# A change to a kernel

A Trainium2 kernel in raw Bass. Each change is traced through the code before it is run; then its result is given, and at the end why.

## The inputs

From the reference program:

~~~python
kernel_name = 'mk_gps_d2_gnn_r16_c5dbf4'
~~~

The reference program's inputs, by name, type and shape:

~~~text
x: float32 [625, 512]
src: int32 [20625]
dst: int32 [20625]
edge_attr_20: float32 [20625, 20]
edge_attr_4: float32 [20625, 4]
edge_weight: float32 [20625]
L0_gnn_W_l: float32 [512, 512]
L0_gnn_W_r: float32 [512, 512]
L0_gnn_b: float32 [512]
L0_mix_W_qkv: float32 [1536, 512]
L0_mix_W_proj: float32 [512, 512]
L0_mix_b_proj: float32 [512]
L0_ffn_r_w1: float32 [512, 128]
L0_ffn_r_b1: float32 [128]
L0_ffn_r_w2: float32 [128, 3]
L0_ffn_r_b2: float32 [3]
L0_ffn_wq0: float32 [512, 512]
L0_ffn_wk0: float32 [512, 512]
L0_ffn_wv0: float32 [512, 512]
L0_ffn_wo0: float32 [512, 512]
L0_ffn_wq1: float32 [512, 512]
L0_ffn_wk1: float32 [512, 256]
L0_ffn_wv1: float32 [512, 256]
L0_ffn_wo1: float32 [512, 512]
L0_ffn_wq2: float32 [512, 512]
L0_ffn_wk2: float32 [512, 64]
L0_ffn_wv2: float32 [512, 64]
L0_ffn_wo2: float32 [512, 512]
L1_gnn_w_in2f_s: float32 [128, 32]
L1_gnn_w_in2f_v: float32 [128, 32]
L1_gnn_W1: float32 [20, 32]
L1_gnn_b1: float32 [32]
L1_gnn_W2: float32 [32, 192]
L1_gnn_b2: float32 [192]
L1_gnn_w_f2o1_s: float32 [64, 128]
L1_gnn_w_f2o1_v: float32 [64, 128]
L1_gnn_w_f2o2_s: float32 [128, 128]
L1_gnn_w_f2o2_v: float32 [128, 128]
L1_mix_Wq: float32 [512, 512]
L1_mix_bq: float32 [512]
L1_mix_Wk: float32 [512, 512]
L1_mix_bk: float32 [512]
L1_mix_Wv: float32 [512, 512]
L1_mix_bv: float32 [512]
L1_mix_Wp: float32 [512, 512]
L1_mix_bp: float32 [512]
L1_ffn_positions: float32 [128, 512]
L1_ffn_scales: float32 [128]
L1_ffn_value_weight: float32 [128, 512, 512]
L1_ffn_out_W: float32 [512, 512]
L1_ffn_out_b: float32 [512]
~~~

## The kernel

This version passes the check below. Parts that the changes do not touch are left out, as marked.

~~~python
import concourse.bass as bass
import concourse.mybir as mybir
from contextlib import ExitStack
F32 = mybir.dt.float32
F32R = mybir.dt.float32r
BF16 = mybir.dt.bfloat16
F16 = mybir.dt.float16
I32 = mybir.dt.int32
ALU = mybir.AluOpType
ACT = mybir.ActivationFunctionType
AX = mybir.AxisListType
N = 625
D = 512
P = 125
T = N // P
K = D // 128
NT = 628
HN = NT // 2
E = 20625
ET = E // P
CH = 15
NCH = ET // CH
COUNT_CHUNKS = 2
COUNTS = -(-NCH // COUNT_CHUNKS)
COUNT_BANKS = 6
F_FIRST = 1
HALF = 313
FIELD = 4096.0
ROUND = 1.5 * 2.0 ** 35
CENTRE = FIELD / 2 - 1
GROUPS = 3
GT = 56
# ... lines 33 to 39 stand in the diff
EDGE_STEPS = 7
HOT_S = 3
R = 20
F = 32
# ... lines 44 to 61 left out
TILES = [(0, 1), (2, 3), (4,)]
CONTEXT = [("num", 0)]
for i in range(1, T):
    CONTEXT += [("num", i), ("ct", i - 1)]
# ... lines 66 to 72 stand in the diff
UNITS += [("mean", 0), ("hidden", 0), ("logits", 0)] + [(s, i) for s, n in (("xt1", T), ("q1", K), ("k1", K), ("v1", 3)) for i in range(n)]
ITEMS = HEADS * T
# ... lines 75 to 86 left out
UNITS += [(s, i) for s, n in (("xt2", T), ("hn", 2), ("q2", 3), ("k2", 3), ("qT2", T), ("v2", 3), ("kv2", 1)) for i in range(n)]
UNITS += [(s + "2", i) for s, i in CONTEXT] + [("proj2", i) for i in range(3)]
UNITS += [("os1", 0), ("ov1", 0), ("ov1", 1), ("ov1", 2), ("o2", 0), ("o2", 1), ("o2", 2)]
UNITS += [(s, i) for s, n in (("length", 1), ("xt3", T), ("dist", 1), ("outT", T), ("final", 3)) for i in range(n)]
# ... lines 91 to 103 stand in the diff
def splits(unit):
    return sum(u[0] in SPLIT for u in UNITS[:NUMBER[unit] + 1])
# ... lines 106 to 113 left out
def build(nc, A, out):
    with ExitStack() as ctx:
        def sb(name, shape, dt, scope=ctx):
            return scope.enter_context(nc.sbuf_tensor(name, shape, dt))
        def sem(name):
            return ctx.enter_context(nc.semaphore(name))
        X = sb("X", [P, T, D], F32)
        XN = sb("XN", [P, T, D], F32)
        XTh = sb("XTh", [128, K, NT], F32R)
        XTl = sb("XTl", [128, K, NT], F32R)
        with ExitStack() as s:
# ... lines 125 to 127 left out
            factor = sb("factor", [P, GROUPS * GT, 4], F32, s)
            b1c = sb("b1c", [GROUPS * F, 1], F32, s)
            W1d = sb("W1d", [GROUPS * R, GROUPS * F], F32, s)
            W2d = sb("W2d", [GROUPS * F + 1, GROUPS * 128], F32, s)
# ... lines 132 to 138 stand in the diff
        with ExitStack() as s:
            sb("below_gat", [128, 3, K, D], F32, s)
            gatW = sb("gatW", [P, 3, CH, 128], F32, s)
        Wraw, Wh, Wl = ([None, None] for _ in range(3))
        for i in (1, 0):
            Wraw[i], Wh[i], Wl[i] = sb(f"Wraw{i}", [128, K, D], F32), sb(f"Wh{i}", [128, K, D], F32R), sb(f"Wl{i}", [128, K, D], F32R)
        rows = sb("rows", [P, 4, D], F32)
# ... lines 146 to 151 left out
        rdeg = sb("rdeg", [P, T], F32)
# ... lines 153 to 173 left out
        dstI = sb("dstI", [P, ET], I32)
        iota16 = sb("iota16", [P, NT], F16)
        PS = ctx.enter_context(nc.psum_tensor("PS", [128, 8, 512], F32))
        with ExitStack() as area:
# ... lines 178 to 197 stand in the diff
                VAh = sb("VAh", [P, T, PAIRS, VW], F32R, s)
                VAl = sb("VAl", [P, T, PAIRS, VW], F32R, s)
            with ExitStack() as s:
                XWh = sb("XWh", [P, T, D], F32R, s)
                XWl = sb("XWl", [P, T, D], F32R, s)
# ... lines 203 to 205 left out
                sig = sb("sig", [P, T, D], F32, s)
# ... lines 207 to 212 left out
        with ExitStack() as s:
            OTh = sb("OTh", [128, K, NT], F32R, s)
            OTl = sb("OTl", [128, K, NT], F32R, s)
# ... lines 216 to 287 left out
        rows_loaded = sem("rows_loaded")
        w_loaded = [sem(f"w_loaded{i}") for i in range(2)]
        w_split = sem("w_split")
        w_rounded = sem("w_rounded")
# ... lines 292 to 295 left out
        drained_v = sem("drained_v")
# ... lines 297 to 305 left out
        copied = sem("copied")
        added = sem("added")
        at_upper = sem("at_upper")
        at_ready = sem("at_ready")
        at_final = sem("at_final")
        raised = sem("raised")
        lowered = sem("lowered")
        sig_ready = sem("sig_ready")
# ... lines 314 to 327 left out
        f_inputs = sem("f_inputs")
        radial_loaded = [sem(f"radial_loaded{i}") for i in range(2)]
        f_first = sem("f_first")
        f_abs = sem("f_abs")
        f_exp = sem("f_exp")
        f_ln = sem("f_ln")
        f_relu = sem("f_relu")
        f_padded = sem("f_padded")
        f_hidden = sem("f_hidden")
        f_upper = sem("f_upper")
        f_lower = sem("f_lower")
        f_second = sem("f_second")
        f_scaled = sem("f_scaled")
        f_stored = [sem(f"f_stored{i}") for i in range(2)]
# ... lines 342 to 386 left out
        v_product = sem("v_product")
# ... lines 388 to 395 stand in the diff
            body(0, 0, 0)
# ... lines 397 to 432 left out
        def wait_drained(eng, unit):
            eng.wait_ge(drained_s if unit[0] in BY_SCALAR else drained_v, drains(unit))
        def move_rows(eng, dst, src, done):
            for r in ROW_PARTS:
                eng.dma_start(dst[r], src[r]).then_inc(done, 16)
# ... lines 438 to 441 left out
        def _(sp):
# ... lines 443 to 456 left out
            for i, n in ((2, "L1_mix_bq"), (3, "L1_mix_bk")):
                move_rows(sp, rows[:, i, :], A[n].rearrange("(a d) -> a d", a=1).to_broadcast([P, D]), rows_loaded)
            def load_weight(w):
                name = name_of(w)
                if name[:2] == "F_":
# ... lines 462 to 468 stand in the diff
                sp.dma_start(W1d[g * R:(g + 1) * R, g * F:(g + 1) * F], A["W1"]).then_inc(f_consts, 16)
                sp.dma_start(b1c[g * F:(g + 1) * F, :], A["b1"].rearrange("(p a) -> p a", a=1)).then_inc(f_consts, 16)
                sp.dma_start(W2d[g * F:(g + 1) * F, g * 128:(g + 1) * 128], A["W2"]).then_inc(f_consts, 16)
                sp.dma_start(W2d[GROUPS * F:GROUPS * F + 1, g * 128:(g + 1) * 128], A["b2"].rearrange("(a d) -> a d", a=1)).then_inc(f_consts, 16)
            move_rows(sp, cut[:], A["cut"], f_consts)
# ... lines 474 to 485 stand in the diff
                    for i, n in ((0, "L1_mix_bv"), (1, "L1_mix_bp")):
                        move_rows(sp, rows[:, i, :], A[n].rearrange("(a d) -> a d", a=1).to_broadcast([P, D]), rows2_loaded)
# ... lines 488 to 494 stand in the diff
                load_weight(w)
            sp.wait_ge(filled, NUMBER[("kv2", 0)] + 1)
            for i in range(2):
                sp.wait_ge(f_stored[i], LANDED * FPAIRS)
# ... lines 499 to 502 left out
            def v_load(m, parity):
                src = A["values"][bass.ds(2 * m, 2)].rearrange("a (p k) e -> p a k e", k=K)
                sp.dma_start(RAW[:, parity], src).then_inc(v_loaded[parity], 16)
            sp.wait_ge(w_split, WEIGHT["out_W"])
            sp.wait_ge(filled, NUMBER[("proj2", 2)] + 1)
# ... lines 508 to 517 left out
            sp.dma_start(scales[:], A["scales"].rearrange("(a b n) -> a b n", a=1, b=1).to_broadcast([P, 1, ANCHORS])).then_inc(anchors_loaded, 16)
# ... lines 519 to 529 left out
            sp.wait_ge(stored, LANDED * len(TILES))
        @block.gpsimd
        def _(pool):
# ... lines 533 to 540 left out
            g.iota(iotaI[:], pattern=[[1, NT]], base=0, channel_multiplier=0).then_inc(consts_zeroed, 1)
            pool.wait_ge(consts_zeroed, 2)
            g.affine_select(out=ident[:], in_=ident[:], compare_op=ALU.not_equal, fill=1.0, base=0,
                            pattern=[[-1, 128]], channel_multiplier=1).then_inc(consts_ready, 1)
# ... lines 545 to 554 stand in the diff
            g.tensor_copy(W2h[:], W2d[:]).then_inc(f_inputs, 1)
            g.tensor_tensor(factor[:, :, 0:4:3], cut[:].unsqueeze(2).to_broadcast([P, GROUPS * GT, 2]),
                            scalarY[:].unsqueeze(2).to_broadcast([P, GROUPS * GT, 2]), ALU.mult)
            g.tensor_scalar(factor[:, :, 1], cut[:], IS3, 1.0, ALU.mult, ALU.mult)
            g.tensor_copy(factor[:, :, 2], cut[:]).then_inc(f_inputs, 1)
            pool.wait_ge(f_inputs, 2)
            g.tensor_tensor(W2l[:], W2d[:], W2h[:].bitcast(F32), ALU.subtract).then_inc(f_inputs, 1)
            pool.wait_ge(hot_ready, NCH)
            split_weight(0)
            pool.wait_ge(f_padded, 1)
            for n in range(FSTEPS):
                pool.wait_ge(f_upper, n + 1)
# ... lines 567 to 577 stand in the diff
                    for m, tiles in enumerate(TILES):
                        j = slice(tiles[0], tiles[-1] + 1)
                        pool.wait_ge(sig_ready, m + 1)
                        g.tensor_tensor(XN[:, j], XN[:, j], sig[:, j], ALU.mult).then_inc(silu_step, 1)
                        pool.wait_ge(silu_step, m + 1)
                        g.tensor_tensor(X[:, j], X[:, j], XN[:, j], ALU.add).then_inc(x_silu, 1)
# ... lines 584 to 586 left out
            for i in range(ITEMS):
                pool.wait_ge(rinv_ready, i + 1)
                g.tensor_scalar(prob[:, i % 4, 0:N], prob[:, i % 4, 0:N], rinv[:, i:i + 1], 1.0,
                                ALU.mult, ALU.mult).then_inc(prob_ready, 1)
# ... lines 591 to 593 left out
            g.tensor_tensor(INs[:, :, 1], INr[:], INs[:, :, 0].bitcast(F32), ALU.subtract).then_inc(in_split, 1)
            split_weight(WEIGHT["L1_k"])
            pool.wait_ge(xn_ready, 3 * T)
            pool.wait_ge(rows2_loaded, 2 * LANDED)
            g.tensor_tensor(X[:], X[:], rows[:, 1:2, :].to_broadcast([P, T, D]), ALU.add).then_inc(x_bias2, 1)
            def gather(t):
                c, u = t // CH, t % CH
                if u == 0:
                    if c == 2:
                        pool.wait_ge(filled, NUMBER[("v2", 2)] + 1)
# ... lines 604 to 630 left out
            g.tensor_scalar(anchorm[:], anchors[:], -2.0, 1.0, ALU.mult, ALU.mult).then_inc(anchors_step, 1)
# ... lines 632 to 634 left out
            g.tensor_tensor(anchorl[:], anchorm[:], anchorh[:].bitcast(F32), ALU.subtract).then_inc(anchors_step, 1)
            def operand_lowers(m, parity, _):
                for j in range(OPERANDS):
                    pool.wait_ge(op_upper, OPERANDS * m + j + 1)
                    g.tensor_tensor(OPl[:, j], operand_source(j, parity), OPh[:, j].bitcast(F32), ALU.subtract).then_inc(op_lower, 1)
                if before(m, 1):
                    pool.wait_ge(xn_ready, 4 * T)
                    pool.wait_ge(rows3_loaded, LANDED)
                    g.tensor_tensor(X[:], X[:], rows[:, 2:3, :].to_broadcast([P, T, D]), ALU.add).then_inc(x_bias3, 1)
# ... lines 644 to 646 left out
        def _(act):
# ... lines 648 to 651 left out
            def upper(unit, dst, src, scale=1.0):
                a.activation(dst, src, ACT.Copy, scale=scale).then_inc(upper_ready, 1)
# ... lines 654 to 663 stand in the diff
                    wait_filled(u)
                    upper(u, XTh[:, :, tile_columns(j)], slot(u)[:, 0, 0:K * P].rearrange("p (k n) -> p k n", k=K))
# ... lines 666 to 668 left out
            def softplus(j):
                for i in range(2):
# ... lines 671 to 677 left out
                    a.activation(soft[:, i], z, ACT.Abs, bias=b1c[:, 0:1]).then_inc(f_abs, 1)
                    a.activation(hidden_h[:, n], z, ACT.Relu, bias=b1c[:, 0:1]).then_inc(f_relu, 1)
                    if j < FPAIRS - 1:
                        radial_load(act, n + 2, i)
                for i in range(2):
                    act.wait_ge(f_abs, 2 * j + i + 1)
                    a.activation(soft[:, i], soft[:, i], ACT.Exp, scale=-1.0).then_inc(f_exp, 1)
                for i in range(2):
                    act.wait_ge(f_exp, 2 * j + i + 1)
                    act.wait_ge(f_relu, 2 * j + i + 1)
                    a.activation(soft[:, i], soft[:, i], ACT.Ln, scale=0.5, bias=halfc[0:GROUPS * F, 0:1]).then_inc(f_ln, 1)
            for c in range(NCH):
                m = c // COUNT_CHUNKS
                if c == count_end(m):
                    for s in range(T):
                        n = T * m + s
                        act.wait_ge(counted, T * c + s + 1)
                        if m >= 2:
                            act.wait_ge(added, n - T + 1)
                        f = count_fields(m, s)
                        a.activation(f[:, 0, :], PS[0:P, count_bank(n), 0:HALF], ACT.Identity, bias=roundc[:, 1:2]).then_inc(copied, 1)
                        act.wait_ge(copied, n + 1)
                        a.activation(f[:, 1, :], f[:, 0, :], ACT.Identity, bias=roundc[:, 0:1]).then_inc(raised, 1)
                if c == NCH - 2:
                    weight_upper(0)
# ... lines 703 to 732 stand in the diff
                n_full[0] += 1
                act.wait_ge(value_ready, n_full[0])
                upper(unit, dst, src)
# ... lines 736 to 744 left out
            def context_upper(stage, dst):
                for j in range(T):
# ... lines 747 to 754 stand in the diff
                              lambda b: b[0:P, 0:len(tiles) * D].rearrange("p (t d) -> p t d", d=D))
            weight_upper(5)
            for m, tiles in enumerate(TILES):
                u = ("v0", m)
                wait_filled(u)
                if m == 0:
                    wait_filled(("agg", 2))
# ... lines 762 to 779 left out
            for part, n in ATTENTION:
# ... lines 781 to 793 left out
                if part == "probT":
                    turned = n
# ... lines 796 to 893 left out
        def _(dve):
            v = nc.vector
            step = [0]
            def link(ins):
                step[0] += 1
                ins.then_inc(vector_step, 1)
                dve.wait_ge(vector_step, step[0])
# ... lines 901 to 916 left out
            def wait_filled(unit):
                dve.wait_ge(filled, NUMBER[unit] + 1)
            def rest(unit, dst, value, upper_part, units=1):
                dve.wait_ge(upper_ready, splits(unit))
                v.tensor_tensor(dst, value, upper_part.bitcast(F32), ALU.subtract).then_inc(drained_v, units)
# ... lines 922 to 951 left out
            for c in range(NCH):
# ... lines 953 to 959 left out
                if c == count_end(m):
                    for s in range(T):
# ... lines 962 to 964 left out
                        if m == 0:
                            v.tensor_scalar(f[:, 1, :], f[:, 1, :], ROUND, None, ALU.subtract).then_inc(lowered, 1)
                            dve.wait_ge(lowered, n + 1)
                            v.tensor_tensor(f[:, 0, :], f[:, 0, :], f[:, 1, :], ALU.subtract).then_inc(added, 1)
                        else:
                            v.scalar_tensor_tensor(out=f[:, 0, :], in0=f[:, 1, :], scalar=ROUND, in1=f[:, 0, :],
                                                   op0=ALU.subtract, op1=ALU.subtract).then_inc(lowered, 1)
                            dve.wait_ge(added, n - T + 1)
# ... lines 973 to 975 left out
                            v.tensor_tensor(AT[:, s, 0, :], AT[:, s, 0, :], f[:, 0, :], ALU.subtract).then_inc(added, 1)
# ... lines 977 to 981 left out
                        v.tensor_tensor(hidden_h[:, n], hidden_h[:, n], soft[:, i], ALU.add).then_inc(f_hidden, 1)
# ... lines 983 to 1030 stand in the diff
                if len(valued) >= 3:
                    wait_drained(dve, valued[-3])
                valued.append(unit)
                return full[:, (len(valued) - 1) % 3]
            def value(unit, write, finish):
                buf = buffer_for(unit)
                wait_filled(unit)
# ... lines 1038 to 1041 left out
            def flush():
                while pend:
                    pend.pop(0)()
            def relu(unit, dst, up, rows_, cols, width):
                def view(buf):
                    return buf[0:rows_, 0:cols * width].rearrange("p (c n) -> p c n", c=cols)
                value(unit, lambda buf: v.tensor_scalar(view(buf), slot(unit)[0:rows_, 0:cols, 0:width], 0.0, DH ** -0.5,
                                                        ALU.max, ALU.add).then_inc(value_ready, 1),
# ... lines 1050 to 1055 stand in the diff
            flush()
            for m, tiles in enumerate(TILES):
                u, j = ("v0", m), slice(tiles[0], tiles[-1] + 1)
# ... lines 1059 to 1062 left out
            def blocks_rest(stage, kvh, kvl, zeroed):
# ... lines 1064 to 1074 left out
                ins.then_inc(drained_v, 1)
# ... lines 1076 to 1137 left out
                u, j = ("v1", m), slice(tiles[0], tiles[-1] + 1)
# ... lines 1139 to 1141 left out
            for i in range(ITEMS + LAG + 2):
# ... lines 1143 to 1153 left out
                _, head, turned = attention_steps(i - 1)
# ... lines 1155 to 1164 left out
                u, j = ("proj1", m), slice(tiles[0], tiles[-1] + 1)
# ... lines 1166 to 1404 left out
            for m, tiles in enumerate(TILES):
                u, j = ("final", m), slice(tiles[0], tiles[-1] + 1)
                wait_filled(u)
                v.tensor_tensor(X[:, j], slot(u)[0:P, 0:len(tiles), :], X[:, j], ALU.add).then_inc(drained_v, 1)
        @block.tensor
# ... lines 1410 to 1418 stand in the diff
                mm(dst, lh, rl, start=False, stop=False, skip_group_check=resumed)
                return mm(dst, ll, rh, start=False, stop=stop, skip_group_check=resumed)
            def finish(ins):
                ins.then_inc(filled, 1)
            def transposes(stage, xn_count, src=XN, interleaved=False):
                for j in range(T):
                    u = (stage, j)
                    begin(u)
                    if xn_count is not None:
                        pe.wait_ge(xn_ready, xn_count + j + 1)
                    for k in range(K):
# ... lines 1430 to 1436 stand in the diff
                    pe.wait_ge(w_split, w + 1)
                for i, t in enumerate(tiles):
                    if turned:
                        wait_drained(pe, (turned, t))
# ... lines 1441 to 1451 stand in the diff
                    begin(u)
                    if f == 0:
                        pe.wait_ge(w_split, w + 1)
                    c = slice(f * 128, (f + 1) * 128)
# ... lines 1456 to 1462 stand in the diff
            transposes("xt0", 0)
            wait_drained(pe, ("xt0", T - 1))
            def first_layer(j):
                for i in range(2):
                    n = 2 * j + i
                    pe.wait_ge(radial_loaded[i], 16 * (j + 1))
                    if j > 0:
                        pe.wait_ge(f_abs, n - 1)
                        pe.wait_ge(f_relu, n - 1)
                    mm(PS[0:GROUPS * F, 6 + i, 0:FT * P], W1d[:], radial[:, i], start=True, stop=True).then_inc(f_first, 1)
            for c in range(NCH):
                m, parity = c // COUNT_CHUNKS, c % 2
                pe.wait_ge(hot_ready, c + 1)
                for s in range(T):
                    n = T * m + s
                    if c == m * COUNT_CHUNKS and n >= COUNT_BANKS:
                        pe.wait_ge(copied, n - COUNT_BANKS + 1)
# ... lines 1480 to 1483 left out
                if c == F_FIRST:
# ... lines 1485 to 1504 stand in the diff
            for j in range(T):
                for s in range(T):
# ... lines 1507 to 1513 stand in the diff
                begin(u)
                for i, t in enumerate(tiles):
# ... lines 1516 to 1526 stand in the diff
                wait_drained(pe, ("k" + n, 2))
                wait_drained(pe, ("v" + n, 2))
                pe.wait_ge(v_padded, 1 if n == "0" else 2)
                for r in range(PAIRS):
                    c, i = slice(r * 128, (r + 1) * 128), r % 2 * VW
                    for t in range(T):
                        ins = product(slot(u)[:, r // 2, i:i + VW], (kh[:, t, c], kl[:, t, c]), (vh[:, t, r], vl[:, t, r]), t == 0, t == T - 1)
                finish(ins)
                bh, bl = kv
# ... lines 1536 to 1542 stand in the diff
                        if t == 0:
# ... lines 1544 to 1570 left out
            wait_drained(pe, ("hidden", 0))
# ... lines 1572 to 1580 stand in the diff
                    item = n
                    u, r, o = ("score", item), item // T // 2, 64 * (item // T % 2)
                    begin(u)
                    if item == 0:
                        wait_drained(pe, ("k1", K - 1))
# ... lines 1586 to 1602 left out
                if part == "probT":
                    turned = n
                    u = ("probT", turned)
                    begin(u)
                    pe.wait_ge(prob_ready, turned + 1)
                    for t in range(T):
                        dst = slot(u)[0:P, t // 4, (t % 4) * P:(t % 4 + 1) * P]
# ... lines 1610 to 1616 stand in the diff
                begin(u)
# ... lines 1618 to 1658 left out
            for m, tiles in enumerate(TILES):
# ... lines 1660 to 1664 left out
                for i, t in enumerate(tiles):
                    for c in range(4):
                        left, w = (os1T[:], out2_s) if c == 0 else (ov1T[:, c - 1], out2_v)
# ... lines 1668 to 1686 left out
            def duo_products(m, parity, _):
# ... lines 1688 to 1693 left out
                def added(n):
# ... lines 1695 to 1746 left out
def kernel(**inputs):
# ... lines 1748 to 1794 left out
    A = {n: nc.dram_tensor("in_" + n, x.shape, mb.dt.from_np(x.dtype), kind="ExternalInput").ap() for n, x in arrays.items()}
# ... lines 1796 to 1799 left out
~~~

## The check

Each version is built for the chip and then run in the instruction-level simulator with its race detector on. The run must end, and the outputs must be finite and agree with the reference within bounds. A version can fail by a data race, a semaphore race, a deadlock, NaN or inf, wrong values, a read of memory that it has not written, or a refusal by the build. The simulator fills memory that was never written with NaN and refuses most reads of bytes that still belong to an earlier tile.

## Change 1, to the kernel above

~~~diff
--- before.py
+++ after.py
@@ -33,7 +33,7 @@
 FT = 4
 FSTEPS = GT // FT
 FPAIRS = FSTEPS // 2
-SPLIT_AFTER = FPAIRS // 2
+HALVES = 2 * FSTEPS
 ROW_PARTS = (slice(0, 112), slice(112, P))
 LANDED = 16 * len(ROW_PARTS)
 F_CONSTS = 16 * 4 * GROUPS + 2 * LANDED
@@ -66,7 +66,7 @@
 CONTEXT += [("ct", T - 1)]
 CONTEXT_AND_ROWS = CONTEXT[:-1] + [("proj", 0)] + CONTEXT[-1:] + [("proj", 1), ("proj", 2)]
 UNITS = [(s, i) for s, n in (
-    ("xt0", T), ("xwl", 3), ("deg", 1), ("agg", 3), ("xwr", 3), ("q0", K), ("k0", 3), ("v0", 3), ("kv0", 1))
+    ("xt0", T), ("xwl", 3), ("deg", 1), ("agg", 3), ("q0", K), ("xwr", 3), ("k0", 3), ("v0", 3), ("kv0", 1))
     for i in range(n)]
 UNITS += [(s + "0", i) for s, i in CONTEXT_AND_ROWS]
 LAG = 2
@@ -91,13 +91,33 @@
 BY_SCALAR = {"score", "ov1"}
 SPLIT = {"xt0", "xwl", "q0", "k0", "v0", "kv0", "ct0", "xt1", "q1", "k1", "v1", "probT", "attn",
          "xt2", "k2", "v2", "qT2", "kv2", "ct2", "xt3", "outT"}
-WEIGHTS = [("L0_gnn_W_l", ("xwl", 2)), ("L0_gnn_W_r", ("xwr", 2)), ("L0_q", ("q0", K - 1)),
+WEIGHTS = [("L0_gnn_W_l", ("xwl", 2)), ("L0_q", ("q0", K - 1)), ("L0_gnn_W_r", ("xwr", 2)),
            ("L0_k", ("k0", 2)), ("L0_v", ("v0", 2)), ("L0_proj", ("proj0", 2)),
            ("F_q", ("q1", K - 1)), ("F_k", ("k1", K - 1)), ("F_v", ("v1", 2)), ("F_o", ("proj1", 2)),
            ("L1_q", ("q2", 2)), ("L1_k", ("k2", 2)), ("L1_v", ("v2", 2)), ("L1_p", ("proj2", 2)),
            ("out_W", ("final", 2))]
 NUMBER = {u: n for n, u in enumerate(UNITS)}
 WEIGHT = {n: i for i, (n, _) in enumerate(WEIGHTS)}
+SIDE = (0, 0, 1, 0, 1, 0, 0, 1, 0, 1, 0, 1, 0, 1, 0)
+LOADS = [SIDE[:w + 1].count(SIDE[w]) for w in range(len(WEIGHTS))]
+SHARER = [max((e for e in range(w) if SIDE[e] == SIDE[w]), default=None) for w in range(len(WEIGHTS))]
+BESIDE_FILTERS = [("xwl", t) for t in range(T)] + [("deg", t) for t in range(T)] + [("agg", t) for t in range(T)]
+HALVES_AFTER = (2, 4, 6, 9, 11, 12, 13, 14, 15, 16, 19, 22, 25, 28, 28)
+SLOT = {u: n % 4 for n, u in enumerate(UNITS)}
+for n in range(NUMBER[("xwl", 0)], NUMBER[("agg", 2)] + 1):
+    SLOT[UNITS[n]] = 3 - (n - NUMBER[("xwl", 0)]) % 2
+SLOT_USER = {u: max((e for e in range(n) if SLOT[UNITS[e]] == SLOT[u]), default=None) for n, u in enumerate(UNITS)}
+def unit_ending(stage, t):
+    if stage == "deg":
+        return ("deg", 0) if t == T - 1 else None
+    for m, tiles in enumerate(TILES):
+        if t == tiles[-1]:
+            return stage, m
+    return None
+def halves_beside(n):
+    return range(HALVES_AFTER[n - 1] if n else 0, HALVES_AFTER[n])
+def steps_freed(n):
+    return [h // 2 + 2 for h in halves_beside(n) if h % 2 and h // 2 + 2 < FSTEPS]
 def drains(unit):
     mine = unit[0] in BY_SCALAR
     return sum((u[0] in BY_SCALAR) == mine for u in UNITS[:NUMBER[unit] + 1])
@@ -132,7 +152,9 @@
             W2h = sb("W2h", [GROUPS * F + 1, GROUPS * 128], F32R, s)
             W2l = sb("W2l", [GROUPS * F + 1, GROUPS * 128], F32R, s)
             soft = sb("soft", [GROUPS * F, 2, FT * P], F32, s)
-            fields_b = sb("fields_b", [P, T - 2, 2, HALF], F32, s)
+            with ExitStack() as early:
+                fields_b = sb("fields_b", [P, T - 2, 2, HALF], F32, early)
+            hTh = sb("hTh", [GROUPS * F + 1, 2, FT * P], F32R, s)
         with ExitStack() as s:
             RAW = sb("RAW", [128, 2, 2, K, D], F32, s)
             TS = sb("TS", [128, 4, 2, D], F32, s)
@@ -178,20 +200,20 @@
             with ExitStack() as s:
                 hotS = sb("hotS", [P, 2, CH, N + 1], BF16, s)
                 hotD = sb("hotD", [P, 2, CH, HALF + 1], BF16, s)
-                srcI = sb("srcI", [P, ET], I32, s)
-                dstF = sb("dstF", [P, ET], F32, s)
-                dstHigh = sb("dstHigh", [P, ET], F32, s)
                 dstMod = sb("dstMod", [P, ET], F32, s)
                 dstWeight = sb("dstWeight", [P, ET], F32, s)
                 with ExitStack() as early:
                     iotaI = sb("iotaI", [P, NT], I32, early)
+                    srcI = sb("srcI", [P, ET], I32, early)
+                    dstF = sb("dstF", [P, ET], F32, early)
+                    dstHigh = sb("dstHigh", [P, ET], F32, early)
                 fields_a = sb("fields_a", [P, 2, 2, HALF], F32, s)
                 AT = sb("AT", [P, T, 2, HALF], F32, s)
                 hidden_h = sb("hidden_h", [GROUPS * F, FSTEPS, FT * P], F32, s)
             ATh = sb("ATh", [P, T, NT], F32R, area)
             ATl = sb("ATl", [P, T, NT], F32R, area)
             with ExitStack() as s:
-                hTh = sb("hTh", [GROUPS * F + 1, 2, FT * P], F32R, s)
+                sb("below_hT", [P, 2 * T * D], F32, s)
                 hTl = sb("hTl", [GROUPS * F + 1, 2, FT * P], F32R, s)
                 filt = sb("filt", [P, 2, FT, GROUPS * 128], F32, s)
             with ExitStack() as s:
@@ -388,8 +410,7 @@
         v_added = sem("v_added")
         stored = sem("stored")
         def slot(unit):
-            s = 2 * (NUMBER[unit] % 4)
-            return PS[:, s:s + 2, :]
+            return PS[:, 2 * SLOT[unit]:2 * SLOT[unit] + 2, :]
         def name_of(w):
             return WEIGHTS[w][0]
         def for_chunks(eng, body):
@@ -462,7 +483,7 @@
                     src = A["ffn"][bass.ds(option, 1), "qkvo".index(name[2])].rearrange("a (k p) n -> p (a k) n", p=128)
                 else:
                     src = A[name].rearrange("(k p) n -> p k n", p=128)
-                sp.dma_start(Wraw[w % 2][:], src).then_inc(w_loaded[w % 2], 16)
+                sp.dma_start(Wraw[SIDE[w]][:], src).then_inc(w_loaded[SIDE[w]], 16)
             load_weight(0)
             sp.wait_ge(f_zeroed, 2)
             for g in range(GROUPS):
@@ -474,12 +495,14 @@
             move_rows(sp, scalarY[:], A["scalar_y"], f_consts)
             for i in range(2):
                 radial_load(sp, i, i)
+            sp.wait_ge(w_split, SHARER[1] + 1)
+            load_weight(1)
             for n in range(FSTEPS):
                 i, g = n % 2, GROUPS * FT
                 sp.wait_ge(f_scaled, 2 * n + 2)
                 move_rows(sp, filters[:, n * g:(n + 1) * g, :], filt[:, i].rearrange("p s (g f) -> p (s g) f", f=128), f_stored[i])
-            load_weight(1)
-            for w in range(2, WEIGHT["out_W"]):
+            load_weight(2)
+            for w in range(3, WEIGHT["out_W"]):
                 if name_of(w) == "L1_k":
                     wait_drained(sp, ("proj1", 2))
                     sp.dma_start(INr[:], A["w_in"].rearrange("(k p) n -> p k n", p=128)).then_inc(in_loaded, 16)
@@ -488,7 +511,7 @@
                 if name_of(w) == "L1_p":
                     wait_drained(sp, ("hn", 1))
                     move_rows(sp, nodes.rearrange("(j p) f -> p j f", p=P), hnode[:], nodes_stored)
-                sp.wait_ge(w_split, w - 1)
+                sp.wait_ge(w_split, SHARER[w] + 1)
                 if name_of(w) == "F_q":
                     sp.wait_ge(chosen, 1)
                     option = sp.value_load(choice[0:1, 0:1], min_val=0, max_val=2)
@@ -545,10 +568,10 @@
             g.tensor_copy(iota16[:], iotaI[:]).then_inc(consts_ready, 1)
             def split_weight(w):
                 if w == WEIGHT["out_W"]:
-                    pool.wait_ge(w_loaded[w % 2], 16 * (w // 2 + 1))
-                    g.tensor_copy(Wh[w % 2][:], Wraw[w % 2][:]).then_inc(w_rounded, 1)
+                    pool.wait_ge(w_loaded[SIDE[w]], 16 * LOADS[w])
+                    g.tensor_copy(Wh[SIDE[w]][:], Wraw[SIDE[w]][:]).then_inc(w_rounded, 1)
                 pool.wait_ge(w_rounded, w + 1)
-                g.tensor_tensor(Wl[w % 2][:], Wraw[w % 2][:], Wh[w % 2][:].bitcast(F32), ALU.subtract).then_inc(w_split, 1)
+                g.tensor_tensor(Wl[SIDE[w]][:], Wraw[SIDE[w]][:], Wh[SIDE[w]][:].bitcast(F32), ALU.subtract).then_inc(w_split, 1)
             g.memset(W1d[:], 0.0).then_inc(f_zeroed, 1)
             g.memset(W2d[:], 0.0).then_inc(f_zeroed, 1)
             pool.wait_ge(f_consts, F_CONSTS)
@@ -567,11 +590,10 @@
                 if n >= 2:
                     pool.wait_ge(f_second, 2 * n - 2)
                 g.tensor_tensor(hTl[0:GROUPS * F, n % 2], hidden_h[:, n], hTh[0:GROUPS * F, n % 2].bitcast(F32), ALU.subtract).then_inc(f_lower, 1)
+            split_weight(1)
             pool.wait_ge(xn_ready, T)
             pool.wait_ge(rows_loaded, 4 * LANDED)
             g.tensor_tensor(X[:], X[:], rows[:, 1:2, :].to_broadcast([P, T, D]), ALU.add).then_inc(x_bias, 1)
-            pool.wait_ge(f_scaled, 2 * FSTEPS)
-            split_weight(1)
             for w in range(2, WEIGHT["F_v"] + 1):
                 if w == 4:
                     pool.wait_ge(x_bias, 1)
@@ -654,10 +676,10 @@
             def wait_filled(unit):
                 act.wait_ge(filled, NUMBER[unit] + 1)
             def weight_upper(w):
-                act.wait_ge(w_loaded[w % 2], 16 * (w // 2 + 1))
-                if w >= 2:
-                    wait_filled(WEIGHTS[w - 2][1])
-                a.activation(Wh[w % 2][:], Wraw[w % 2][:], ACT.Copy).then_inc(w_rounded, 1)
+                act.wait_ge(w_loaded[SIDE[w]], 16 * LOADS[w])
+                if SHARER[w] is not None:
+                    wait_filled(WEIGHTS[SHARER[w]][1])
+                a.activation(Wh[SIDE[w]][:], Wraw[SIDE[w]][:], ACT.Copy).then_inc(w_rounded, 1)
             def transposed_upper(stage):
                 for j in range(T):
                     u = (stage, j)
@@ -703,30 +725,26 @@
                 if pair_behind(c) is not None:
                     softplus(pair_behind(c))
             act.wait_ge(f_padded, 1)
-            for n in range(FSTEPS):
+            def hidden_upper(n):
                 act.wait_ge(f_hidden, n + 1)
                 if n >= 2:
                     act.wait_ge(f_second, 2 * n - 2)
                 a.activation(hTh[0:GROUPS * F, n % 2], hidden_h[:, n], ACT.Copy).then_inc(f_upper, 1)
-                if n == SPLIT_AFTER:
+            hidden_upper(0)
+            hidden_upper(1)
+            for n, (stage, t) in enumerate(BESIDE_FILTERS):
+                u = unit_ending(stage, t)
+                if stage == "xwl" and u:
+                    tiles = TILES[u[1]]
+                    wait_filled(u)
+                    upper(u, XWh[:, tiles[0]:tiles[-1] + 1], slot(u)[0:P, 0:len(tiles), :])
+                for step in steps_freed(n):
+                    hidden_upper(step)
+                if n == 1:
                     act.wait_ge(at_final, 1)
                     a.activation(ATh[:, :, 0:2 * HALF], AT[:].rearrange("p t h n -> p t (h n)"), ACT.Copy).then_inc(at_upper, 1)
-            for m, tiles in enumerate(TILES):
-                u = ("xwl", m)
-                if m == 0:
-                    act.wait_ge(f_scaled, 2 * FSTEPS)
+                if (stage, t) == ("deg", 0):
                     weight_upper(1)
-                    for i in range(2):
-                        act.wait_ge(f_stored[i], LANDED * FPAIRS)
-                wait_filled(u)
-                upper(u, XWh[:, tiles[0]:tiles[-1] + 1], slot(u)[0:P, 0:len(tiles), :])
-            weight_upper(2)
-            for m, tiles in enumerate(TILES):
-                j = slice(tiles[0], tiles[-1] + 1)
-                if m == 2:
-                    weight_upper(3)
-                wait_drained(act, ("xwr", m))
-                a.activation(sig[:, j], XN[:, j], ACT.Sigmoid).then_inc(sig_ready, 1)
             n_full = [0]
             def upper_of_full(unit, dst, view, buf=full):
                 src = view(buf[:, n_full[0] % 3])
@@ -747,8 +765,18 @@
                     u = ("ct" + stage, j)
                     wait_filled(u)
                     upper(u, dst[:, :, tile_columns(j)], slot(u)[:, 0, 0:K * P].rearrange("p (k n) -> p k n", k=K))
+            for i in range(2):
+                act.wait_ge(f_stored[i], LANDED * FPAIRS)
             for f in range(K):
                 upper_of_full(("q0", f), QTh[:, f], lambda b: b[:, 0:NT])
+                if f == 0:
+                    act.wait_ge(f_scaled, HALVES)
+                    weight_upper(2)
+            weight_upper(3)
+            for m, tiles in enumerate(TILES):
+                j = slice(tiles[0], tiles[-1] + 1)
+                wait_drained(act, ("xwr", m))
+                a.activation(sig[:, j], XN[:, j], ACT.Sigmoid).then_inc(sig_ready, 1)
             weight_upper(4)
             for m, tiles in enumerate(TILES):
                 upper_of_full(("k0", m), KEh[:, tiles[0]:tiles[-1] + 1],
@@ -983,48 +1011,49 @@
             dve.wait_ge(counted, T * NCH)
             v.memset(hTh[GROUPS * F:GROUPS * F + 1].bitcast(F32), 1.0)
             v.memset(hTl[GROUPS * F:GROUPS * F + 1].bitcast(F32), 0.0).then_inc(f_padded, 1)
-            dve.wait_ge(added, T * COUNTS)
-            v.tensor_scalar(AT[:, :, 0, :], AT[:, :, 0, :], CENTRE * COUNTS, None, ALU.add)
-            link(v.tensor_scalar(AT[:, :, 1, :], AT[:, :, 1, :], 1.0 / FIELD, None, ALU.mult))
-            v.memset(ATh[:, :, N + 1:NT].bitcast(F32), 0.0).then_inc(at_final, 1)
             dve.wait_ge(f_inputs, 3)
-            for n in range(FSTEPS):
-                i = n % 2
-                if n >= 2:
-                    dve.wait_ge(f_stored[i], LANDED * (n // 2))
-                for h in range(2):
-                    dve.wait_ge(f_second, 2 * n + h + 1)
-                    r = factor[:, (2 * n + h) * 2 * GROUPS:(2 * n + h + 1) * 2 * GROUPS, :].rearrange("p (s g) k -> p s (g k)", s=2)
-                    v.tensor_tensor(filt[:, i, 2 * h:2 * h + 2].rearrange("p s (m f) -> p s m f", f=F),
-                                    PS[0:P, 2 * h:2 * h + 2, 0:GROUPS * 128].rearrange("p s (m f) -> p s m f", f=F),
-                                    r.unsqueeze(3).to_broadcast([P, 2, 4 * GROUPS, F]), ALU.mult).then_inc(f_scaled, 1)
-            dve.wait_ge(at_upper, 1)
-            v.tensor_tensor(ATl[:, :, 0:2 * HALF], AT[:].rearrange("p t h n -> p t (h n)"),
-                            ATh[:, :, 0:2 * HALF].bitcast(F32), ALU.subtract).then_inc(at_ready, 1)
-            for m, tiles in enumerate(TILES):
-                u, j = ("xwl", m), slice(tiles[0], tiles[-1] + 1)
-                if m == 0:
-                    dve.wait_ge(at_ready, 1)
-                rest(u, XWl[:, j], slot(u)[0:P, 0:len(tiles), :], XWh[:, j])
-            u = ("deg", 0)
-            wait_filled(u)
-            link(v.tensor_scalar(rdeg[:], slot(u)[0:P, 0, 0:2 * T].rearrange("p (t c) -> p t c", c=2)[:, :, 0], 1.0, None, ALU.max))
-            v.reciprocal(rdeg[:], rdeg[:]).then_inc(drained_v, 1)
-            for m, tiles in enumerate(TILES):
-                u = ("agg", m)
-                wait_filled(u)
-                if m == 0:
-                    wait_drained(dve, ("deg", 0))
-                    dve.wait_ge(rows_loaded, 4 * LANDED)
-                for i, t in enumerate(tiles):
-                    ins = v.scalar_tensor_tensor(out=XN[:, t], in0=slot(u)[0:P, i, :], scalar=rdeg[:, t:t + 1],
-                                                 in1=rows[:, 0], op0=ALU.mult, op1=ALU.add)
-                ins.then_inc(drained_v, 1)
-            for m, tiles in enumerate(TILES):
-                u, j = ("xwr", m), slice(tiles[0], tiles[-1] + 1)
-                wait_filled(u)
-                wait_drained(dve, ("agg", m))
-                v.tensor_tensor(XN[:, j], slot(u)[0:P, 0:len(tiles), :], XN[:, j], ALU.add).then_inc(drained_v, 1)
+            def scale_half(q):
+                n, h = q // 2, q % 2
+                if n >= 2 and h == 0:
+                    dve.wait_ge(f_stored[n % 2], LANDED * (n // 2))
+                dve.wait_ge(f_second, q + 1)
+                r = factor[:, q * 2 * GROUPS:(q + 1) * 2 * GROUPS, :].rearrange("p (s g) k -> p s (g k)", s=2)
+                v.tensor_tensor(filt[:, n % 2, 2 * h:2 * h + 2].rearrange("p s (m f) -> p s m f", f=F),
+                                PS[0:P, 2 * h:2 * h + 2, 0:GROUPS * 128].rearrange("p s (m f) -> p s m f", f=F),
+                                r.unsqueeze(3).to_broadcast([P, 2, 4 * GROUPS, F]), ALU.mult).then_inc(f_scaled, 1)
+            for n, (stage, t) in enumerate(BESIDE_FILTERS):
+                u = unit_ending(stage, t)
+                if stage == "xwl" and u:
+                    tiles = TILES[u[1]]
+                    j = slice(tiles[0], tiles[-1] + 1)
+                    rest(u, XWl[:, j], slot(u)[0:P, 0:len(tiles), :], XWh[:, j])
+                if stage == "deg" and u:
+                    wait_filled(u)
+                    link(v.tensor_scalar(rdeg[:], slot(u)[0:P, 0, 0:2 * T].rearrange("p (t c) -> p t c", c=2)[:, :, 0], 1.0, None, ALU.max))
+                    v.reciprocal(rdeg[:], rdeg[:]).then_inc(drained_v, 1)
+                if stage == "agg" and u:
+                    tiles = TILES[u[1]]
+                    wait_filled(u)
+                    if u[1] == 0:
+                        wait_drained(dve, ("deg", 0))
+                        dve.wait_ge(rows_loaded, 4 * LANDED)
+                    for i, tile in enumerate(tiles):
+                        ins = v.scalar_tensor_tensor(out=XN[:, tile], in0=slot(u)[0:P, i, :], scalar=rdeg[:, tile:tile + 1],
+                                                     in1=rows[:, 0], op0=ALU.mult, op1=ALU.add)
+                    ins.then_inc(drained_v, 1)
+                for q in halves_beside(n):
+                    scale_half(q)
+                if n == 0:
+                    dve.wait_ge(added, T * COUNTS)
+                    v.tensor_scalar(AT[:, :, 0, :], AT[:, :, 0, :], CENTRE * COUNTS, None, ALU.add)
+                    link(v.tensor_scalar(AT[:, :, 1, :], AT[:, :, 1, :], 1.0 / FIELD, None, ALU.mult))
+                    v.memset(ATh[:, :, N + 1:NT].bitcast(F32), 0.0).then_inc(at_final, 1)
+                if n == 2:
+                    dve.wait_ge(at_upper, 1)
+                    v.tensor_tensor(ATl[:, :, 0:2 * HALF], AT[:].rearrange("p t h n -> p t (h n)"),
+                                    ATh[:, :, 0:2 * HALF].bitcast(F32), ALU.subtract).then_inc(at_ready, 1)
+            for i in range(2):
+                dve.wait_ge(f_stored[i], LANDED * FPAIRS)
             pend = []
             valued = []
             def buffer_for(unit):
@@ -1050,6 +1079,12 @@
                       lambda buf: rest(unit, dst, view(buf), up))
             for f in range(K):
                 relu(("q0", f), halves(QTl[:, f]), halves(QTh[:, f]), 128, 2, HN)
+            flush()
+            for m, tiles in enumerate(TILES):
+                u, j = ("xwr", m), slice(tiles[0], tiles[-1] + 1)
+                wait_filled(u)
+                wait_drained(dve, ("agg", m))
+                v.tensor_tensor(XN[:, j], slot(u)[0:P, 0:len(tiles), :], XN[:, j], ALU.add).then_inc(drained_v, 1)
             for m, tiles in enumerate(TILES):
                 j = slice(tiles[0], tiles[-1] + 1)
                 relu(("k0", m), KEl[:, j], KEh[:, j], P, len(tiles), D)
@@ -1410,9 +1445,8 @@
         def _(pe):
             mm = nc.tensor.matmul
             def begin(unit):
-                n = NUMBER[unit]
-                if n >= 4:
-                    wait_drained(pe, UNITS[n - 4])
+                if SLOT_USER[unit] is not None:
+                    wait_drained(pe, UNITS[SLOT_USER[unit]])
             def product(dst, left, right, start, stop, resumed=False):
                 (lh, ll), (rh, rl) = left, right
                 mm(dst, lh, rh, start=start, stop=False, skip_group_check=resumed)
@@ -1430,7 +1464,7 @@
                         c = slice(k, D, K) if interleaved else slice(k * 128, (k + 1) * 128)
                         ins = nc.tensor.transpose(slot(u)[:, 0, k * P:(k + 1) * P], src[:, j, c], ident[0:P, 0:P])
                     finish(ins)
-            def row_unit(stage, w, m, left, turned):
+            def row_unit(stage, w, m, left, turned, beside):
                 u, tiles = (stage, m), TILES[m]
                 begin(u)
                 if m == 0:
@@ -1441,11 +1475,14 @@
                     for k in range(K):
                         c = slice(t * P, (t + 1) * P)
                         ins = product(slot(u)[0:P, i, :], (left[0][:, k, c], left[1][:, k, c]),
-                                      (Wh[w % 2][:, k], Wl[w % 2][:, k]), k == 0, k == K - 1)
-                finish(ins)
-            def node_rows(stage, w, left=(XTh, XTl), turned=None):
+                                      (Wh[SIDE[w]][:, k], Wl[SIDE[w]][:, k]), k == 0, k == K - 1)
+                    if t == tiles[-1]:
+                        finish(ins)
+                    if beside:
+                        beside(stage, t)
+            def node_rows(stage, w, left=(XTh, XTl), turned=None, beside=None):
                 for m in range(len(TILES)):
-                    row_unit(stage, w, m, left, turned)
+                    row_unit(stage, w, m, left, turned, beside)
             def node_columns(stage, w):
                 for f in range(K):
                     u = (stage, f)
@@ -1456,7 +1493,7 @@
                     for h in range(2):
                         n = slice(h * HN, (h + 1) * HN)
                         for k in range(K):
-                            ins = product(slot(u)[:, h, 0:HN], (Wh[w % 2][:, k, c], Wl[w % 2][:, k, c]),
+                            ins = product(slot(u)[:, h, 0:HN], (Wh[SIDE[w]][:, k, c], Wl[SIDE[w]][:, k, c]),
                                           (XTh[:, k, n], XTl[:, k, n]), k == 0, k == K - 1)
                     finish(ins)
             pe.wait_ge(consts_ready, 2)
@@ -1485,20 +1522,23 @@
                     pe.wait_ge(f_consts, F_CONSTS)
                 if pair_behind(c) is not None:
                     first_layer(pair_behind(c))
-            pe.wait_ge(copied, T * COUNTS)
-            pe.wait_ge(f_inputs, 3)
-            pe.wait_ge(f_padded, 1)
-            for n in range(FSTEPS):
-                pe.wait_ge(f_lower, n + 1)
-                for h in range(2):
-                    if n:
-                        pe.wait_ge(f_scaled, 2 * n + h - 1)
+            def second_layer(stage, t):
+                for q in halves_beside(BESIDE_FILTERS.index((stage, t))):
+                    n, h = q // 2, q % 2
+                    if q == 0:
+                        pe.wait_ge(copied, T * COUNTS)
+                        pe.wait_ge(f_inputs, 3)
+                    if h == 0:
+                        pe.wait_ge(f_lower, n + 1)
+                    if q >= 2:
+                        pe.wait_ge(f_scaled, q - 1)
                     for b in (2 * h, 2 * h + 1):
                         c = tile_columns(b)
                         ins = product(PS[0:P, b, 0:GROUPS * 128], (hTh[:, n % 2, c], hTl[:, n % 2, c]), (W2h[:], W2l[:]), True, True)
                     ins.then_inc(f_second, 1)
-            pe.wait_ge(f_scaled, 2 * FSTEPS)
-            node_rows("xwl", 0)
+            pe.wait_ge(f_abs, FSTEPS)
+            pe.wait_ge(f_relu, FSTEPS)
+            node_rows("xwl", WEIGHT["L0_gnn_W_l"], beside=second_layer)
             u = ("deg", 0)
             begin(u)
             pe.wait_ge(at_ready, 1)
@@ -1507,7 +1547,9 @@
                     c = slice(j * P, (j + 1) * P)
                     mm(slot(u)[0:P, 0, 2 * j:2 * j + 2], ATh[:, s, c], onesr[0:P, 0:2], start=(s == 0), stop=False)
                     ins = mm(slot(u)[0:P, 0, 2 * j:2 * j + 2], ATl[:, s, c], onesr[0:P, 0:2], start=False, stop=(s == T - 1))
-            finish(ins)
+                if j == T - 1:
+                    finish(ins)
+                second_layer("deg", j)
             wait_drained(pe, ("xwl", 2))
             for m, tiles in enumerate(TILES):
                 u = ("agg", m)
@@ -1516,11 +1558,14 @@
                     for s in range(T):
                         c = slice(t * P, (t + 1) * P)
                         ins = product(slot(u)[0:P, i, :], (ATh[:, s, c], ATl[:, s, c]), (XWh[:, s], XWl[:, s]), s == 0, s == T - 1)
-                finish(ins)
-            node_rows("xwr", 1)
-            node_columns("q0", 2)
-            node_rows("k0", 3)
-            node_rows("v0", 4)
+                    if t == tiles[-1]:
+                        finish(ins)
+                    second_layer("agg", t)
+            pe.wait_ge(f_scaled, HALVES)
+            node_columns("q0", WEIGHT["L0_q"])
+            node_rows("xwr", WEIGHT["L0_gnn_W_r"])
+            node_rows("k0", WEIGHT["L0_k"])
+            node_rows("v0", WEIGHT["L0_v"])
             def linear_attention(n, kh, kl, vh, vl, qh, ql, kv, ctx):
                 u = ("kv" + n, 0)
                 begin(u)
@@ -1536,7 +1581,7 @@
                 for part, t in CONTEXT_AND_ROWS if n == "0" else CONTEXT:
                     u = (part + n, t)
                     if part == "proj":
-                        row_unit("proj0", 5, t, (OTh, OTl), "ct0")
+                        row_unit("proj0", WEIGHT["L0_proj"], t, (OTh, OTl), "ct0", None)
                         continue
                     begin(u)
                     if part == "num":
@@ -1572,9 +1617,9 @@
             finish(mm(slot(u)[0:1, 0, 0:3], hidden[:], logit_w[:], start=True, stop=True))
             transposes("xt1", T)
             wait_drained(pe, ("xt1", T - 1))
-            node_columns("q1", 6)
-            node_columns("k1", 7)
-            node_rows("v1", 8)
+            node_columns("q1", WEIGHT["F_q"])
+            node_columns("k1", WEIGHT["F_k"])
+            node_rows("v1", WEIGHT["F_v"])
             pe.wait_ge(pt_padded, 1)
             for part, n in ATTENTION:
                 if part == "score":
@@ -1610,7 +1655,7 @@
                         ins = nc.tensor.transpose(dst, prob[:, turned % 4, tile_columns(t)], ident[0:P, 0:P])
                     finish(ins)
             wait_drained(pe, ("attn", HEADS - 1))
-            node_rows("proj1", 9)
+            node_rows("proj1", WEIGHT["F_o"])
             transposes("xt2", 2 * T)
             for m, tiles in enumerate(((0, 1, 2, 3), (4,))):
                 u = ("hn", m)
~~~

### Trace

1. Hunks in order.
- Constants: `HALVES` = 28 replaces `SPLIT_AFTER`.
- `UNITS`: q0 goes before xwr.
- `WEIGHTS`: L0_q becomes 1 and W_r becomes 2. New tables are `SIDE`, `LOADS`, `SHARER`, `BESIDE_FILTERS`, `HALVES_AFTER`, `SLOT` and `SLOT_USER`.
- SBUF: hTh moves over fields_b. srcI, dstF and dstHigh go under fields_a. below_hT pushes hTl and filt up.
- `slot()`: uses `SLOT` (PSUM banks).
- SP: weight loads follow `SIDE`, and load 1 comes before the filter stores.
- Pool: `split_weight(1)` comes right after the f_lower loop.
- ACT: hidden_upper, the xwl uppers and ATh are interleaved. q0 comes before the sigmoids.
- DVE: `scale_half` is interleaved with xwl, deg and agg. xwr follows q0.
- PE: `begin` uses `SLOT_USER`, and `second_layer` runs beside each row tile.

2. PSUM slots. Numbers are xt0 0-4, xwl 5-7, deg 8, agg 9-11, q0 12-15, xwr 16-18. Units 5 to 11 get slots 3,2,3,2,3,2,3, which is banks 4-7, while the filter halves use banks 0-3. `SLOT_USER` gives 5→3, 6→2, 7→5, 8→6, 9→7, 10→8, 11→9, 12→4, 13→1, 14→10, 15→11, 16→12. Every previous user is the nearest one.

3. Who used those banks last? The first layer used banks 6 and 7, read by ACT's Abs and Relu. `pe.wait_ge(f_abs, FSTEPS)` and the `f_relu` line stand before xwl 0 (banks 6, 7). The counts used banks 0-5. `pe.wait_ge(copied, T * COUNTS)` runs at q == 0, after tile 0 of xwl 0, before any write to banks 0-3 and before xwl 1 takes banks 4 and 5. Half q=2 rewrites banks 0 and 1 after `f_scaled` 1, and q=27 rewrites 2 and 3 after `f_scaled` 26. Unit q0 takes banks 0 and 1 after `f_scaled` 28. No bank conflict appears.

4. Can the interleaving lock? The halves per place are 0-1, 2-3, 4-5, 6-8, 9-10, 11, 12, 13, 14, 15, 16-18, 19-21, 22-24, 25-27, none. Freed steps on ACT are 2, 3, 4, 5, 6, 7, -, 8, -, 9, 10, 11 and 12, 13. Together with 0 and 1, each of the 14 steps occurs once, in order.
- First place: PE q=0 needs f_lower 1, from hidden_upper(0). DVE scales 0 and 1, then sets `at_final`.
- Place 1: PE finishes xwl 0, then q=2 and 3. ACT waits for xwl 0, then hidden_upper(3) needs f_second 4, which is q=3. ATh then needs `at_final`, set at DVE's place 0.
- Place 3: q=8 needs f_lower 5, i.e. step 4, done at ACT's place 2 with f_second 6. It also needs f_scaled 7; DVE does q=6 at place 3, after xwl 1's rest, whose upper ACT makes once xwl 1 is filled. `finish` precedes `beside`, so this closes.

5. Later places.
- Place 9: deg is finished before q=15. DVE waits for deg, then scales 15.
- Place 10: q=18 needs step 9, issued at ACT's place 9 with f_second 16.
- Place 11: q=20 needs step 10 (f_second 18).
- Place 12: q=22 needs step 11 (f_second 20), q=24 step 12 (f_second 22).
- Place 13: q=26 needs step 13 (f_second 24).
- agg 1 begins after deg is drained (DVE's place 9), agg 2 after agg 0 (DVE's place 11).
The stores supply `f_stored`. SP enters their loop after load 1, which needs `w_split` 1, and Pool supplies that before its f_lower loop. No cycle.

6. Weights. SIDE places 0, 1, 3, 5, 6, 8, 10, 12, 14 on side 0 and 2, 4, 7, 9, 11, 13 on side 1. LOADS for 14 is 9, and 6 + 9 = 15.
- Load 1 waits for split 0; weight_upper(1) waits for xwl 2.
- weight_upper(2) waits for `f_scaled` 28 and its load, which SP issues after the last store. xwr then needs w_split 3.
- Load 3 needs w_split 2. weight_upper(3) follows all q0 uppers and waits for q0 3 filled.
- weight_upper(4) waits for xwr 2, and 5 for k0 2, both reachable where they stand.
From index 6 on, SIDE equals the old parity, so unseen uses of `w % 2` there would still agree.

7. weight_upper(6) now waits for proj0 2 rather than v0 2, and its place is left out. Could it stand before ct0's uppers? It already needs the F_q load, which SP holds behind `sp.wait_ge(chosen, 1)`. The choice presumably comes from the logits unit, after proj0 in `UNITS`, so the new wait should ask nothing later. The setter of `chosen` is unseen.

8. Side 1's memory. Wraw1, Wh1 and Wl1 take bytes 0 to 24576 of the overlay that holds the filter constants. Load 2 follows `sp.wait_ge(f_scaled, 2 * n + 2)` at n=13, so factor, W2h and hTh have been read. ACT waits for HALVES before Wh1. Side 0 begins at 24576, and hTh at 4000 bytes is smaller than the 7512-byte fields_b it covers, so the early load 1 and Wl0 write touch no filter constant.

9. hTh over fields_b. DVE memsets row 96 after its count loop, whose last wait on `lowered` covers its own reads of the fields_b bytes under hTh. ACT's last fields writes were awaited by those reads. ACT writes hTh only after `f_padded`, incremented on DVE behind all of it. hTh row 96 and hTl row 96 are both written before PE reads.

10. The area. hotS 37560 + hotD 18840 + dstMod and dstWeight 1320 = 57720. fields_a ends at 62728, then come AT to 75248 and hidden_h to 103248. Opposite, ATh and ATl end at 25120, XWh and XWl at 45600, hTl at 49600, filt at 61888. So XWh, hTl and filt, now live together with AT and hidden_h, stop 840 bytes below AT. Alignment padding does not plausibly eat that. filt covers part of fields_a, but the filter matmuls wait for `copied` 30, and DVE's last wait on `lowered`, before `scale_half`, covers its own reads of fields_a. hTl's memset lies on hotD after `counted` 55. XWh lies on hotS, written after a `filled` that follows all counting.

11. fields_a now also covers srcI, dstF and dstHigh. The `added` wait only from m = 2, on n - T + 1, suggests that m = 0 goes into AT, so fields_a would first be written at chunk 3. That is safe if these three are only intermediates to dstMod, dstWeight and a float source index. The code that reads them is left out.

12. sig and the order of counts. xwr is absent from SPLIT, so `splits` still follows ACT's order xwl, q0, k0. drained_v runs xwl, deg, agg, q0, xwr: the added `flush()` drains all q0 before xwr's add. VAh shares bytes with XWh, and ACT waits for agg 2 before v0's first upper; v0 needs split 4, which Pool does after the silu products. Both ACT and DVE wait for the last `f_stored` before q0's buffers, covering the removed ACT waits.

13. ATh is ready for deg: columns 0-625 from ACT, the tail memset before `at_final`, ATl under `at_ready`, awaited by PE. `wait_drained(pe, ("xwl", 2))` guards agg's XWl. rdeg is drained before agg's scalar read.

14. Weighing: no printed line yields a fault. The riskiest new access is ACT's write of XWh and DVE's of filt beneath the live AT and hidden_h, closed by below_hT and the sum 61888 < 62728. The residual doubt is srcI under fields_a, whose readers are unseen. The forecast is a pass.

Verdict before the run: it passes the check (chance of passing: 82 in 100).

### Result

The version passed the check. It also gave the right result on a Trainium2 chip.

## Why change 1 passed

A near version failed with a data race:

~~~text
RaceCondition: Single-core race (core 0)
READ(AT) without proper synchronization with prior op WRITE(filt) which is DVE instruction #467, but this READ is only synchronized with DVE instructions through #464.
Prior Instruction I-3156 : DVE TensorTensor wait:S[f_second]>=4 out=[dt.float32@filt_set+2304:[[3072, 125], [1, 768]]] in=[dt.float32@PS_set+1024:[[4096, 125], [512, 2], [1, 384]], dt.float32@factor_set+72:[[672, 125], [1, 24], [0, 32]]] op=AluOpType.mult  update:S[f_scaled]++1
[cut]
~~~

From that version to this one:

~~~diff
--- before.py
+++ after.py
@@ -153,5 +153,7 @@
             W2l = sb("W2l", [GROUPS * F + 1, GROUPS * 128], F32R, s)
             soft = sb("soft", [GROUPS * F, 2, FT * P], F32, s)
-            fields_b = sb("fields_b", [P, T - 2, 2, HALF], F32, s)
+            with ExitStack() as early:
+                fields_b = sb("fields_b", [P, T - 2, 2, HALF], F32, early)
+            hTh = sb("hTh", [GROUPS * F + 1, 2, FT * P], F32R, s)
         with ExitStack() as s:
             RAW = sb("RAW", [128, 2, 2, K, D], F32, s)
@@ -207,5 +209,4 @@
                     dstHigh = sb("dstHigh", [P, ET], F32, early)
                 fields_a = sb("fields_a", [P, 2, 2, HALF], F32, s)
-                sb("below_AT", [P, 790 - 196], F32, s)
                 AT = sb("AT", [P, T, 2, HALF], F32, s)
                 hidden_h = sb("hidden_h", [GROUPS * F, FSTEPS, FT * P], F32, s)
@@ -214,5 +215,4 @@
             with ExitStack() as s:
                 sb("below_hT", [P, 2 * T * D], F32, s)
-                hTh = sb("hTh", [GROUPS * F + 1, 2, FT * P], F32R, s)
                 hTl = sb("hTl", [GROUPS * F + 1, 2, FT * P], F32R, s)
                 filt = sb("filt", [P, 2, FT, GROUPS * 128], F32, s)
~~~

The easiest place to break is the SBUF overlay in `area`. `scale_half` writes `filt` while `AT` is still live, because ACT copies `AT` only at place 1 and DVE's `ATl` subtraction comes at place 2.

Here, before alignment padding, `ATh`, `ATl` and `below_hT` end at 45600, `hTl` at 49600 and `filt` at 61888. On that count `fields_a` ends at 62728, where `AT` starts, so about 840 bytes stay free. The line that keeps this right is `hTh = sb("hTh", ...)` placed over `fields_b`, outside `area`.

The near version kept `hTh` between `below_hT` and `hTl`. Before alignment padding, its `filt` then ran from 53600 to 65888. Before alignment padding, `below_AT`, 2376 bytes, put `AT` at 65104, an overlap of 784 bytes on that count. The message's output, `filt_set+2304` for 768 floats, spans bytes 62816 to 65888 on that count and waits for `f_second` 4. That is q = 3, which DVE issues after `at_final`. The reader is likely ACT's copy into `ATh`: it waits for `at_final` but not for this later write.

Moving `hTh` out lowers `filt` by 4000 bytes, enough even with `below_AT` removed. The rule comes from the code and the message: tensors sharing bytes need an order between their accesses, and `at_final` gives none for a later `filt` write.

The trace in hindsight. Step 10 decided it: it added up both stacks and found `filt` ending 840 bytes below `AT`, which recounts correctly before alignment padding.

Step 8's claim that side 0 touches no filter constant rested on left-out tensors. Step 7's order for `chosen` and step 11's first write of `fields_a` at chunk 3 also rested on left-out lines. The pass shows no failure from these three places in the simulator; the correct chip run agrees for its result, but does not prove each assumed address or order.

To carry over. When work is moved to overlap an earlier phase, add up in bytes every tensor that becomes live together in overlaid SBUF scopes, and check that a ready semaphore also holds back later writes to shared bytes.
